# A change to a kernel

A Trainium2 kernel in raw Bass. Each change is traced through the code before it is run; then its result is given, and at the end why.

## The inputs

From the reference program:

~~~python
kernel_name = 'mk_adj_ffn_d1_adj_r2_1f863c'
_drawn_inputs = setup_inputs
def setup_inputs(seed: int=0):
    np.random.seed(seed)
    _w = jnp.asarray
    def _rec_inputs():
        import jax
        import jax.numpy as jnp
        _gk = jax.random.key(seed)
        x = -0.0002928 + 1 * jax.random.normal(jax.random.fold_in(_gk, 1), (32, 256, 256), jnp.float32)
        _a = jax.random.bernoulli(jax.random.fold_in(_gk, 2), 0.0625, (256, 256))
        adj = _a.astype(jnp.int32)
        return (x, adj)
    x, adj = _rec_inputs()
    def _L0_gnn_setup():
        import jax, jax.numpy as jnp
        import numpy as np
        D_MODEL = 256
        NUM_HEADS = 8
        D_HEAD = D_MODEL // NUM_HEADS
        B, N = (4, 1024)
        key = jax.random.key(seed)
        ks = jax.random.split(key, 10)
        s = 1.0 / np.sqrt(D_MODEL)
        inp = {'h': jax.random.normal(ks[0], (B, N, D_MODEL), dtype=jnp.float32), 'adj': jax.random.randint(ks[1], (N, N), 0, 2, dtype=jnp.int32), 'Wq': jax.random.uniform(ks[2], (D_MODEL, D_MODEL), jnp.float32, -s, s), 'bq': jax.random.uniform(ks[3], (D_MODEL,), jnp.float32, -s, s), 'Wk': jax.random.uniform(ks[4], (D_MODEL, D_MODEL), jnp.float32, -s, s), 'bk': jax.random.uniform(ks[5], (D_MODEL,), jnp.float32, -s, s), 'Wv': jax.random.uniform(ks[6], (D_MODEL, D_MODEL), jnp.float32, -s, s), 'bv': jax.random.uniform(ks[7], (D_MODEL,), jnp.float32, -s, s), 'Wo': jax.random.uniform(ks[8], (D_MODEL, D_MODEL), jnp.float32, -s, s), 'bo': jax.random.uniform(ks[9], (D_MODEL,), jnp.float32, -s, s)}
        return inp
    _L0_gnn_all = _L0_gnn_setup()
    _L0_gnn_in = {k: v for k, v in _L0_gnn_all.items() if k in ('Wq', 'bq', 'Wk', 'bk', 'Wv', 'bv', 'Wo', 'bo')}
    del _L0_gnn_all
    def _L0_ffn_setup():
        import jax, jax.numpy as jnp
        import numpy as np
        NEXPERTS = 16
        key = jax.random.key(seed)
        k1, k2, k3, k4 = jax.random.split(key, 4)
        B, S, D = (4, 1024, 256)
        E, Sets, F = (16, 4, 32)
        scale = 0.02
        return {'x': jax.random.normal(k1, (B, S, D), dtype=jnp.float32), 'controller': jax.random.normal(k2, (D, E, Sets), dtype=jnp.float32) * scale, 'f1': jax.random.normal(k3, (D, E, Sets, F), dtype=jnp.float32) * scale, 'f2': jax.random.normal(k4, (E, Sets, F, D), dtype=jnp.float32) * scale}
    _L0_ffn_all = _L0_ffn_setup()
    _L0_ffn_in = {k: v for k, v in _L0_ffn_all.items() if k in ('controller', 'f1', 'f2')}
    del _L0_ffn_all
    return {'x': x, 'adj': adj, 'L0_gnn_Wq': _L0_gnn_in['Wq'], 'L0_gnn_bq': _L0_gnn_in['bq'], 'L0_gnn_Wk': _L0_gnn_in['Wk'], 'L0_gnn_bk': _L0_gnn_in['bk'], 'L0_gnn_Wv': _L0_gnn_in['Wv'], 'L0_gnn_bv': _L0_gnn_in['bv'], 'L0_gnn_Wo': _L0_gnn_in['Wo'], 'L0_gnn_bo': _L0_gnn_in['bo'], 'L0_ffn_controller': _L0_ffn_in['controller'], 'L0_ffn_f1': _L0_ffn_in['f1'], 'L0_ffn_f2': _L0_ffn_in['f2']}
def setup_inputs(seed=0):
    import zlib
    import numpy as np
    out = dict(_drawn_inputs(seed))
    spreads = {}
    factors = {'L0_gnn_bq': 28.886, 'L0_gnn_bk': 64.0, 'L0_gnn_bv': 2.804}
    for name, (base, spread) in spreads.items():
        noise = np.random.default_rng([zlib.crc32(name.encode()), seed]).standard_normal(out[name].shape)
        drawn = base * np.exp(spread * noise) if base else spread * noise
        out[name] = jnp.asarray(drawn.astype(out[name].dtype))
    for name, factor in factors.items():
        out[name] = (out[name] * factor).astype(out[name].dtype)
    return out
~~~

## The kernel

This version passes the check below. Parts that the changes do not touch are left out, as marked.

~~~python
from contextlib import ExitStack
import numpy as np
import concourse.bass as bass
from concourse import mybir
F32 = mybir.dt.float32
F32R = mybir.dt.float32r
BF16 = mybir.dt.bfloat16
I32 = mybir.dt.int32
ALU = mybir.AluOpType
ACT = mybir.ActivationFunctionType
AX = mybir.AxisListType
# ... lines 12 to 18 stand in the diff
    DH = D // HEADS
    KT = D // P
    QT = N // P
    G = HEADS * DH // P
    HPG = P // DH
    PAIRS = HEADS // 2
    SCALE = float(1.0 / np.sqrt(DH))
    TILES = B * N // P
# ... lines 27 to 32 left out
    GPT = P // T
    CG = CT * GPT
# ... lines 35 to 39 left out
    assert D == 2 * P and N == 2 * P and DH == 32 and ES == 64 and F == 32 and CG == P and B % 4 == 0
    scratch = nc.dram_tensor("scratch", (CHUNKS * CG, ES * D), F32, kind="Internal").ap()
    def by_group(c, q):
        rows = slice(c * CG, c * CG + CG) if isinstance(c, int) else bass.ds(c * CG, CG)
        return scratch[rows, 4 * q * D:4 * (q + 1) * D]
    def by_expert(c, tile):
        first = c * CG + GPT * tile
        rows = slice(first, first + GPT) if isinstance(c, int) else bass.ds(first, GPT)
# ... lines 48 to 50 left out
    with ExitStack() as ctx:
        def sb(name, shape, dt=F32):
            return ctx.enter_context(nc.sbuf_tensor(name, shape, dt))
        def sem(name):
            return ctx.enter_context(nc.semaphore(name))
        X1 = sb("X1", [P, TILES, D])
        f1s = sb("f1s", [P, KT, ES, F])
        f2s = sb("f2s", [P, QUADS, D])
# ... lines 59 to 75 stand in the diff
        nanv = sb("nanv", [P, 2, QT])
        floor = (nc.sbuf_base + 31) // 32 * 32
        at = [floor]
        def place(name, shape, dt=F32):
            v = nc.alloc_sbuf_tensor_at(name, shape, dt, offset=at[0])
            at[0] += int(np.prod(shape[1:])) * (2 if dt == BF16 else 4)
            return v
        parts = place("parts", [P, 4, G, N], F32R)
        stack = place("stack", [P, 2, HPG, 2, G * N], F32R)
        PTs = place("PTs", [P, HEADS, QT * N])
        Ps = place("Ps", [P, 2, QT, 2, N])
        WT = place("WT", [P, 4, KT, D])
        Vs = place("Vs", [P, 2, QT, D])
        hT = place("hT", [P, KT, N])
        rexp = place("rexp", [P, QT, D])
        rbc = place("rbc", [P, G, N])
# ... lines 92 to 98 stand in the diff
        adjs = PTs[:, 4, :].bitcast(I32).rearrange("p (t k) -> p t k", t=QT)
        adjf = PTs[:, 5, :].rearrange("p (t k) -> p t k", t=QT)
        at[0] = floor
        XS = place("XS", [P, KT, ES, CG])
        h2 = place("h2", [P, 2, UT, D])
        h2T = place("h2T", [P, KT, UT * P])
        LT = h2T[:, 0, :]
        permT = place("permT", [P, CT * P])
        inner = h2T[:, :, :].rearrange("p k (b g) -> p (k b) g", g=CG)
        stage = place("stage", [P, SLOTS, 4, D])
        XRlast = nc.alloc_sbuf_tensor_at("XRlast", [P, CT, 4, D], F32, offset=floor)
        XR = stage
        assert at[0] >= attention_end
        one = place("one", [P, 2, UT * P])
        permBD = place("permBD", [P, 2, 2, 4, P])
        assert at[0] <= nc.sbuf_usable_end
        banks = ctx.enter_context(nc.psum_tensor("bank", [P, 8, 512], F32))
        bank = [banks[:, i, :] for i in range(8)]
        S = bank[0:3]
        PTb = bank[4:6]
        Ob = bank[6]
        M = (bank[7], bank[3])
        w_in = sem("w_in")
        ffn_in = sem("ffn_in")
        x_in = [sem("x_in0"), sem("x_in1")]
        consts = sem("consts")
        zeroed = sem("zeroed")
        setup_dve = sem("setup_dve")
        wt_ready = sem("wt_ready")
        wt_saved = sem("wt_saved")
        dve_chain = sem("dve_chain")
        act_chain = sem("act_chain")
# ... lines 131 to 133 left out
        root_done = sem("root_done")
# ... lines 135 to 141 left out
        s_ready = sem("s_ready")
        max_done = sem("max_done")
        exp_done = sem("exp_done")
        pt_ready = sem("pt_ready")
        pt_dve = sem("pt_dve")
        pt_act = sem("pt_act")
# ... lines 148 to 171 left out
        def in_loop(n):
            return not isinstance(n, int)
        def batches(eng, body):
            body(0, 0, False)
            body(1, 1, False)
            with eng.Fori(1, B // 2 - 1) as i:
                for par in range(2):
                    body(i * 2 + par, par, False)
            body(B - 2, 0, False)
            body(B - 1, 1, True)
        def xbatch(v, b):
            return v[:, b * QT:b * QT + QT, :] if isinstance(b, int) else v[:, bass.ds(b * QT, QT), :]
        def xtile(i):
# ... lines 185 to 190 stand in the diff
            src = bank[4 + (8 * u + m) % 3][:, :].rearrange("p (g e) -> p g e", e=ES)
            return copy(XS[:, k, :, GPT * tile:GPT * tile + GPT].rearrange("p e g -> p g e"), src)
        def one_hot_block(half, j):
            r = slice(32 * j, 32 * j + 32)
            return (permBD[r, half, :, j, :],
                    bank[3][r, half * 2 * P:(half + 1) * 2 * P].rearrange("p (t e) -> p t e", t=2))
        def out_bank(s):
            return bank[(7, 0, 1, 2)[s % 4]]
# ... lines 199 to 208 left out
        def _(sp):
# ... lines 210 to 212 left out
            def load_x(b, par):
                if in_loop(b) or (b - par) * 8 > 0:
                    sp.wait_ge(x_in[par], (b - par) * 8)
                sp.dma_start(xbatch(X1, b), xbatch(xt, b)).then_inc(x_in[par], 16)
            def stack_parts(b, par):
                sp.wait_ge(q_saved, b + 1)
                sp.wait_ge(k_saved, b + 1)
                for j in range(HPG):
                    src = parts[32 * j:32 * j + 32, :, :, :].rearrange("p s g n -> p s (g n)")
                    for r, chosen in enumerate((slice(0, 3, 2), slice(0, 4, 3), slice(1, 3, 1), slice(1, 4, 2))):
                        sp.dma_start(stack[32 * r:32 * r + 32, par, j, :, :].bitcast(F32), src[:, chosen, :].bitcast(F32))\
# ... lines 224 to 228 left out
            with sp.Fori(1, B // 2 - 1) as i:
# ... lines 230 to 236 left out
            for half in range(2):
                sp.dma_start(ctl[:, :, half, :], controller.rearrange("(t p) e s -> p t (e s)", p=P)).then_inc(ffn_in, 16)
# ... lines 239 to 246 left out
            def gather(c, tile):
# ... lines 248 to 250 left out
                else:
                    if in_loop(c) or c * (CT // 2) + tile // 2 > 0:
                        sp.wait_ge(sc_ready, c * (CT // 2) + tile // 2)
                sp.dma_start(XR[:, tile % 2, :, :], by_expert(c, tile)).then_inc(gathered[tile % 2], 16)
            def store(c, s):
                n = c * (CT // 2) + s
                sp.wait_ge(fin_done, n + 1)
                tiles = slice(2 * n, 2 * n + 2) if isinstance(n, int) else bass.ds(n * 2, 2)
                sp.dma_start(ot[:, tiles, :], X1[:, tiles, :]).then_inc(out_done, 16)
# ... lines 260 to 275 left out
                             scratch[rows, :].rearrange("(c two) (e d) -> (two e) c d", two=2, d=D))\
                    .then_inc(last_in[i], 16)
            for s in range(CT // 2):
                store(CHUNKS - 1, s)
            sp.wait_ge(out_done, CHUNKS * (CT // 2) * 16)
# ... lines 281 to 291 stand in the diff
            for t in range(T):
                nc.gpsimd.memset(tie[:, 0, t:t + 1], float(values[t])).then_inc(zeroed, 1)
            pool.wait_ge(bias_done, 1)
            def add_bo(b, par, last):
                pool.wait_ge(ln_done, b + 1)
                xb = xbatch(X1, b)
                nc.gpsimd.tensor_tensor(xb, xb, bob[:, :, :], ALU.add).then_inc(bo_added, 1)
            batches(pool, add_bo)
            def keep(c, u):
                n = c * UNITS + u
                pool.wait_ge(perm_done, n + 1)
                if in_loop(c) or (c - 1) * (CT // 2) + 2 * u + 2 > 0:
                    pool.wait_ge(sc_ready, (c - 1) * (CT // 2) + 2 * u + 2)
                nc.gpsimd.tensor_tensor(permT[:, u * UT * P:(u + 1) * UT * P], one[:, u % 2, :], one[:, u % 2, :],
                                        ALU.mult).then_inc(kept, 1)
            for u in range(UNITS):
                keep(0, u)
            with pool.Fori(1, CHUNKS) as c:
                for u in range(UNITS):
# ... lines 311 to 317 stand in the diff
                    for ib in range(KT):
                        last = nc.tensor.transpose(bank[k][:, ib * D + ob * P:ib * D + ob * P + P],
# ... lines 320 to 326 stand in the diff
            pe.wait_ge(bias_done, 1)
            def h_transpose(b):
                pe.wait_ge(ln_done, b + 1)
                if in_loop(b) or b > 0:
                    pe.wait_ge(v_saved, b)
                for t in range(QT):
                    for k in range(KT):
                        last = nc.tensor.transpose(M[0][:, k * N + t * P:k * N + t * P + P],
                                                   hn[:, t, k * P:k * P + P], ident[:, :])
                last.then_inc(hT_ready, 1)
            def project(w, m, ready):
                for g in range(G):
                    for k in range(KT):
                        last = nc.tensor.matmul(m[:, g * N:g * N + N], WT[:, w, k, g * P:g * P + P], hT[:, k, :],
                                                start=(k == 0), stop=(k == KT - 1))
                last.then_inc(ready, 1)
            def q_project(b):
                pe.wait_ge(hT_saved, b + 1)
                if isinstance(b, int) and b < 3:
                    if in_loop(b) or b > 0:
                        pe.wait_ge(q_saved, b)
                else:
                    if in_loop(b) or b - 2 > 0:
                        pe.wait_ge(res_done, b - 2)
                project(0, M[1], q_ready)
            def k_project(b):
                pe.wait_ge(hT_saved, b + 1)
                project(1, M[0], k_ready)
            def v_project(b):
                pe.wait_ge(k_saved, b + 1)
                for t in range(QT):
                    for k in range(KT):
# ... lines 359 to 389 stand in the diff
                if g == 0:
                    if in_loop(b) or b > 0:
                        pe.wait_ge(onorm_done, b)
                    pe.wait_ge(v_saved, b + 1)
                for k in range(QT):
                    for j in range(HPG):
                        h = g * HPG + j
                        last = nc.tensor.matmul(Ob[32 * j:32 * j + 32, g * N:g * N + N],
                                                Vs[:, par, k, h * DH:h * DH + DH], PTs[:, h, k * N:k * N + N],
                                                start=(k == 0), stop=(k == QT - 1))
                last.then_inc(pv_ready, 1)
            def r_transpose(b, last):
# ... lines 402 to 404 left out
                else:
                    if in_loop(b) or b > 0:
                        pe.wait_ge(res_done, b)
                for g in range(G):
                    for t in range(QT):
                        last = nc.tensor.transpose(M[1][:, g * N + t * P:g * N + t * P + P],
                                                   rexp[:, t, g * P:g * P + P], ident[:, :])
                last.then_inc(rbc_ready, 1)
            def o_project(b):
                pe.wait_ge(onorm_done, b + 1)
                pe.wait_ge(rbc_saved, b + 1)
                for t in range(QT):
                    for g in range(G):
                        last = nc.tensor.matmul(M[1][:, t * D:t * D + D], OT[:, g, t * P:t * P + P], WT[:, 3, g, :],
                                                start=(g == 0), stop=(g == G - 1))
# ... lines 420 to 422 left out
            k_project(0)
            v_project(0)
            h_transpose(1)
            def batch(b, par, last):
                first = isinstance(b, int) and b == 0
                late = isinstance(b, int) and b >= B - 2
# ... lines 429 to 455 stand in the diff
            pe.wait_ge(ffn_in, 16 * 4)
            pe.wait_ge(zeroed, 2 + T)
            pe.wait_ge(res_done, B)
            def unit_transpose(n, par):
                pe.wait_ge(h2_done, n + 1)
                for k in range(KT):
                    for t in range(UT):
                        last = nc.tensor.transpose(bank[k][:, t * P:t * P + P],
                                                   h2[:, par, t, k * P:k * P + P], ident[:, :])
                last.then_inc(h2T_ready, 1)
            def logits(n):
                pe.wait_ge(h2T_saved, n + 1)
                if in_loop(n) or n > 0:
                    pe.wait_ge(perm_done, n)
                for k in range(KT):
                    last = nc.tensor.matmul(bank[2][:, :], ctl[:, k, :, :], h2T[:, k, :],
                                            start=(k == 0), stop=(k == KT - 1))
                last.then_inc(log_ready, 1)
            def one_hot_transpose(n, par):
                pe.wait_ge(perm_done, n + 1)
                if in_loop(n) or 2 * n > 0:
                    pe.wait_ge(pbd_dve, 2 * n)
                if in_loop(n) or 2 * n > 0:
                    pe.wait_ge(pbd_act, 2 * n)
                for t in range(UT):
                    last = nc.tensor.transpose(bank[3][:, t * P:t * P + P],
                                               one[:, par, t * P:t * P + P], ident[:, :])
                last.then_inc(pbt_ready, 1)
            def select(c, u, t):
                n = c * UNITS + u
                half = t // 2
                pe.wait_ge(pbd_dve, 2 * n + half + 1)
                pe.wait_ge(pbd_act, 2 * n + half + 1)
                for k in range(KT):
# ... lines 490 to 493 left out
                    elif m == 0:
                        if in_loop(c) or c * QUADS > 0:
                            pe.wait_ge(st_dve, c * QUADS)
                        if in_loop(c) or c * QUADS > 0:
                            pe.wait_ge(st_act, c * QUADS)
                    nc.tensor.matmul(bank[4 + m % 3][:, :], h2[:, u % 2, t, k * P:k * P + P],
                                     permBD[:, half, t % 2, :, :], start=True, stop=True).then_inc(sel_ready, 1)
            def expand(c, q):
                if q > 1:
                    per, before = relu_half(q - 2)
                    pe.wait_ge((in_act, in_dve)[q % 2], c * per + before + 1)
# ... lines 505 to 510 left out
            def contract(c, q):
                n = c * QUADS + q
                per, before = relu_half(q)
                pe.wait_ge((in_act, in_dve)[q % 2], c * per + before + 1)
# ... lines 515 to 528 left out
            def scatter_last(s):
# ... lines 530 to 535 left out
                for tt in range(2):
                    for j in range(4):
                        pr = (2 * s + tt) * 4 + j
# ... lines 539 to 542 left out
            def scatter(c, s):
# ... lines 544 to 548 left out
                for tt in range(2):
                    pe.wait_ge(gathered[tt], (n + 1) * 16)
                    for j in range(4):
                        pr = (2 * s + tt) * 4 + j
# ... lines 553 to 594 left out
                scatter_last(s)
        @block.scalar
        def _(act):
            for t, b in ((bqs, bq), (bks, bk), (bvs, bv)):
# ... lines 599 to 619 stand in the diff
                nc.scalar.copy(Vs[:, par, :, :], M[0][:, :].rearrange("p (t d) -> p t d", t=QT)).then_inc(v_saved, 1)
            def save_high(b, par, which, ready, bias, done):
                act.wait_ge(ready, b + 1)
                if which == 0:
                    for h in range(2):
                        if in_loop(b) or stacked_before(b, par) > 0:
                            act.wait_ge(stacked[1 - par][h], stacked_before(b, par))
                for g in range(G):
                    last = nc.scalar.activation(parts[:, 2 * which, g, :], M[1 - which][:, g * N:g * N + N], ACT.Identity,
                                                bias=bias[:, g:g + 1])
                last.then_inc(done, 1)
            def stacked_before(b, par):
                return 128 * ((b + 1) // 2) if isinstance(b, int) else (b + par) * 64
            def save_q(b, par):
# ... lines 634 to 656 stand in the diff
                    act.wait_ge(pv_ready, 2 * b + h // 4 - 1)
                nc.scalar.copy(PTs[:, h, :], PTb[h % 2][:, :]).then_inc(pt_act, 1)
# ... lines 659 to 694 stand in the diff
            def save_h2T(n):
                act.wait_ge(h2T_ready, n + 1)
                if in_loop(n) or n > 0:
                    act.wait_ge(perm_done, n)
                for k in range(KT):
                    last = nc.scalar.copy(h2T[:, k, :], bank[k][:, :])
                last.then_inc(h2T_saved, 1)
            def save_one_hot(n, half):
                act.wait_ge(pbt_ready, n + 1)
                if in_loop(n) or n * 8 - 4 + 4 * half > 0:
                    act.wait_ge(sel_ready, n * 8 - 4 + 4 * half)
                for j in (0, 1):
                    last = nc.scalar.copy(*one_hot_block(half, j))
# ... lines 708 to 723 left out
            def experts(c):
                def save_inner(q):
# ... lines 726 to 728 left out
                    nc.scalar.activation(inner[:, q % INNERS, :], bank[q % 2][:, 0:CG], ACT.Relu).then_inc(in_act, 1)
                save_inner(0)
                for q in range(QUADS):
# ... lines 732 to 735 left out
                    if in_loop(c) or c * uses_of_slot(s) + q // SLOTS > 0:
# ... lines 737 to 753 left out
        def _(dve):
            chain = [0, 0]
            def link(ins):
                chain[1] += 1
                ins.then_inc(dve_chain, 1)
                dve.wait_ge(dve_chain, chain[0] + chain[1])
            dve.wait_ge(w_in, 16 * 9)
            link(nc.vector.tensor_scalar(adjf, adjs, 0, None, ALU.not_equal))
# ... lines 762 to 770 stand in the diff
                                    bank[4][:, 0:D].unsqueeze(1).broadcast_to([P, 2, D]), ALU.add).then_inc(bias_done, 1)
            def mark(ins):
                chain[1] += 1
                ins.then_inc(dve_chain, 1)
            def chain_wait():
                dve.wait_ge(dve_chain, chain[0] + chain[1])
            def root_step(i, n, variance):
                X, Y, A, C = (root[:, j, 0:n] for j in range(4))
                if i == 0:
                    return nc.vector.tensor_scalar(X, variance, EPS, None, ALU.add)
                if i == 1:
                    return nc.vector.tensor_scalar(Y.bitcast(I32), X.bitcast(I32), -0.5, float(0x5f3759df),
                                                   ALU.mult, ALU.add)
                if i % 3 == 2:
                    return nc.vector.scalar_tensor_tensor(A, Y, -0.5, Y, ALU.mult, ALU.mult)
                if i % 3 == 0:
                    return nc.vector.tensor_tensor(C, A, X, ALU.mult)
                return nc.vector.scalar_tensor_tensor(Y, C, 1.5, Y, ALU.add, ALU.mult)
            ROOT_STEPS = 11
# ... lines 790 to 805 stand in the diff
                chain_wait()
                if i == 1:
# ... lines 808 to 817 stand in the diff
                low = nc.vector.scalar_tensor_tensor(parts[:, 2 * which + 1, g, :], M[1 - which][:, g * N:g * N + N],
                                                     (bqs, bks)[which][:, g:g + 1],
# ... lines 820 to 832 stand in the diff
                    dve.wait_ge(pv_ready, 2 * b + h // 4 - 1)
                nc.vector.tensor_copy(PTs[:, h, :], PTb[h % 2][:, :]).then_inc(pt_dve, 1)
            def reciprocals(b):
                dve.wait_ge(exp_done, b * 8 + 8)
                link(nc.vector.reciprocal(rsum[:, :, :], sums[:, :, :]))
                for t in range(QT):
                    last = nc.vector.tensor_scalar(
                        rexp[:, t, :].rearrange("p (h d) -> p h d", h=HEADS),
                        rsum[:, :, t:t + 1].broadcast_to([P, HEADS, DH]), nanv[:, 1, t:t + 1], None, ALU.mult)
                last.then_inc(rexp_done, 1)
            def normalise(b):
                dve.wait_ge(rbc_saved, b + 1)
                dve.wait_ge(pv_ready, 2 * b + 2)
                nc.vector.tensor_tensor(OT[:, :, :], Ob[:, :].rearrange("p (g q) -> p g q", g=G), rbc[:, :, :],
                                        ALU.mult)\
                    .then_inc(onorm_done, 1)
            def residual(b):
# ... lines 850 to 852 left out
                nc.vector.tensor_tensor(xb, xb, M[1][:, :].rearrange("p (t d) -> p t d", t=QT), ALU.add)\
                    .then_inc(res_done, 1)
            def sums_of_result(b):
                dve.wait_ge(res_done, b + 1)
                nc.vector.memset(newt[:, :], 0.0)
                for t in range(QT):
                    last = nc.vector.bn_stats(stats[:, t, :], xtile(b * QT + t))
                mark(last)
            def keep_statistics(b):
# ... lines 862 to 935 stand in the diff
            chain[0], chain[1] = chain[0] + chain[1], 0
            save_pt(B - 1, 6)
# ... lines 938 to 944 stand in the diff
            inverse_root(TILES, mv2[:, :, 1])
            base = chain[0] + chain[1]
            def norm_unit(n, par):
                if in_loop(n) or n * 8 - 8 > 0:
                    dve.wait_ge(sel_ready, n * 8 - 8)
                for t in range(UT):
                    tile = n * UT + t
                    if isinstance(n, int):
                        mean, r = mv2[:, tile, 0:1], root[:, 1, tile:tile + 1]
                    else:
                        mean = mv2[:, bass.ds(tile, 1), 0:1].rearrange("p a b -> p (a b)")
                        r = root[:, 1, bass.ds(tile, 1)]
                    last = nc.vector.tensor_scalar(h2[:, par, t, :], xtile(tile), mean, r, ALU.subtract, ALU.mult)
                last.then_inc(h2_done, 1)
            def one_hot(n, par):
                dve.wait_ge(log_ready, n + 1)
                link(nc.vector.tensor_tensor(LT.rearrange("p (g t) -> p g t", t=T),
                                             bank[2][:, :].rearrange("p (g t) -> p g t", t=T),
                                             tie[:, :, :].broadcast_to([P, UT * GPT, T]), ALU.add))
                link(nc.vector.tensor_reduce(gmax[:, :], LT.rearrange("p (g t) -> p g t", t=T), AX.X, ALU.max))
                if in_loop(n) or n - 1 > 0:
                    dve.wait_ge(kept, n - 1)
                for half in range(2):
                    r = slice(64 * half, 64 * half + 64)
                    def own(v):
                        return v.rearrange("p (c two t) -> p c two t", two=2, t=T)[:, :, half, :]
                    top = gmax[r, :].rearrange("p (c two) -> p c two", two=2)[:, :, half:half + 1]
                    last = nc.vector.tensor_tensor(own(one[r, par, :]), own(LT[r, :]),
                                                   top.broadcast_to([64, UT * 4, T]), ALU.is_equal)
                last.then_inc(perm_done, 1)
            def save_one_hot(n, half):
                dve.wait_ge(pbt_ready, n + 1)
                if in_loop(n) or n * 8 - 4 + 4 * half > 0:
                    dve.wait_ge(sel_ready, n * 8 - 4 + 4 * half)
                for j in (2, 3):
                    last = nc.vector.tensor_copy(*one_hot_block(half, j))
# ... lines 981 to 1057 left out
    shape = inputs['x'].shape
# ... lines 1059 to 1062 left out
~~~

## The check

Each version is built for the chip and then run in the instruction-level simulator with its race detector on. The run must end, and the outputs must be finite and agree with the reference within bounds. A version can fail by a data race, a semaphore race, a deadlock, NaN or inf, wrong values, a read of memory that it has not written, or a refusal by the build. The simulator fills memory that was never written with NaN and refuses most reads of bytes that still belong to an earlier tile. The race detector takes semaphore waits and drains, with what follows from them, as order. Queue order serves between TensorE's matmuls and transposes, except in the row-tile case below; on another engine it does not order a compute instruction's write after an earlier compute instruction's read, whatever the distance. It also counts as data races, when nothing orders them, two engines on one PSUM bank and 32-partition quadrant, reads included; two matmuls from different row tiles of one tiling mode into one bank and quadrant; and two Pool instructions in which different Q7 cores both read or both write the same 16 partitions, the cores being counted from each operand's start partition. A wait on an engine's compute instruction covers its earlier compute instructions. Most reads of SBUF or PSUM bytes last written under another tensor's name are refused, padding included.

## Change 1, to the kernel above

~~~diff
--- before.py
+++ after.py
@@ -12,7 +12,8 @@
 P = 128
 HEADS = 8
 EPS = 1e-5
-MASKED = -3.0e38
+MASKED = 3.0e38
+HIGHEST = 3.4e38
 T = 16
 def gnn_moe_kernel(nc, x, adj, Wq, bq, Wk, bk, Wv, bv, Wo, bo, controller, f1, f2, out):
     B, N, D = x.shape
@@ -59,17 +60,16 @@
         ctl = sb("ctl", [P, KT, 2, ES])
         tie = sb("tie", [P, 1, T])
         ident = sb("ident", [P, P])
-        identb = sb("identb", [P, P], BF16)
-        stats = sb("stats", [P, 2, 6])
-        mv = sb("mv", [P, QT, 2])
+        stats = sb("stats", [P, 2 * QT, 6])
+        mv = sb("mv", [P, 2 * QT, 2])
         newt = sb("newt", [P, 1])
         mvr = sb("mvr", [P, QT, 2])
         mv2 = sb("mv2", [P, TILES, 2])
         root = sb("root", [P, 4, TILES])
         gmax = sb("gmax", [P, UT * GPT])
-        few = sb("few", [P, 4, 2])
+        few = sb("few", [P, 3, 2])
         bqs, bks, bvs = (few[:, i, :] for i in range(3))
-        shift = few[:, 3, :]
+        shift = sb("shift", [P, 2 * QT])
         nmax = sb("nmax", [P, 2, QT, 2])
         sums = sb("sums", [P, HEADS, QT])
         rsum = sb("rsum", [P, HEADS, QT])
@@ -92,7 +92,7 @@
         hn = place("hn", [P, QT, D])
         OT = place("OT", [P, G, N])
         bob = place("bob", [P, 2, D])
-        maskb = place("maskb", [P, QT, 2, N], BF16)
+        masks = place("masks", [P, QT, N])
         attention_end = at[0]
         bvx = Ps[:, 0, 0, :, 0:P]
         wtmp = PTs[:, 0:4, :].rearrange("p h (a d) -> p (h a) d", a=2)
@@ -185,6 +185,8 @@
             return X1[:, i, :] if isinstance(i, int) else X1[:, bass.ds(i, 1), :].rearrange("p o d -> p (o d)")
         def prev(b):
             return b - 1
+        def s_bank(n):
+            return S[n % 3]
         def copy_selected(copy, u, m):
             t, k = divmod(m, 2)
             tile = u * UT + t
@@ -281,11 +283,9 @@
         @block.gpsimd
         def _(pool):
             nc.gpsimd.memset(ident[:, :], 0.0).then_inc(consts, 1)
-            nc.gpsimd.memset(identb[:, :], 0.0).then_inc(consts, 1)
-            pool.wait_ge(consts, 2)
-            for m in (ident, identb):
-                nc.gpsimd.affine_select(out=m[:, :], in_=m[:, :], compare_op=ALU.not_equal, fill=1.0, base=0,
-                                        pattern=[[-1, P]], channel_multiplier=1).then_inc(consts, 1)
+            pool.wait_ge(consts, 1)
+            nc.gpsimd.affine_select(out=ident[:, :], in_=ident[:, :], compare_op=ALU.not_equal, fill=1.0, base=0,
+                                    pattern=[[-1, P]], channel_multiplier=1).then_inc(consts, 1)
             nc.gpsimd.memset(permBD[:, :, :, :, :], 0.0).then_inc(zeroed, 1)
             nc.gpsimd.memset(one[:, :, :], 0.0).then_inc(zeroed, 1)
             values = np.linspace(0.0, 1e-6, T).astype(np.float32)
@@ -311,7 +311,7 @@
                     keep(c, u)
         @block.tensor
         def _(pe):
-            pe.wait_ge(consts, 4)
+            pe.wait_ge(consts, 2)
             pe.wait_ge(w_in, 16 * 9)
             for k in range(4):
                 for ob in range(KT):
@@ -320,7 +320,7 @@
                                                    wtmp[:, 2 * k + ob, ib * P:ib * P + P], ident[:, :])
                 last.then_inc(wt_ready, 1)
             pe.wait_ge(wt_saved, 4)
-            pe.wait_ge(setup_dve, 2)
+            pe.wait_ge(setup_dve, 1)
             for k in range(KT):
                 last = nc.tensor.matmul(bank[4][:, 0:D], bvx[:, k, :], WT[:, 3, k, :], start=(k == 0), stop=(k == KT - 1))
             last.then_inc(bias_ready, 1)
@@ -359,31 +359,29 @@
                         last = nc.tensor.matmul(M[0][:, t * D:t * D + D], hT[:, k, t * P:t * P + P], WT[:, 2, k, :],
                                                 start=(k == 0), stop=(k == KT - 1))
                 last.then_inc(v_ready, 1)
-            def scores(b, par, pr):
-                if pr < 2:
+            def scores(b, par, n):
+                pr, t = divmod(n, 2)
+                if pr < 2 and t == 0:
                     pe.wait_ge(stacked[par][pr], 128 * (b // 2 + 1) if isinstance(b, int) else (b - par) * 64 + 128)
-                for t in range(QT):
-                    n = 2 * pr + t
-                    before = n - 3 if n > 2 else (-2, -1, -3)[n]
-                    if in_loop(b) or b * 8 + before + 1 > 0:
-                        pe.wait_ge(exp_done, b * 8 + before + 1)
-                    s = S[n % 3]
-                    nc.tensor.matmul(s[:, :], identb[:, :], maskb[:, t, :, :], start=True, stop=False)
-                    for h in range(2):
-                        g, j = divmod(2 * pr + h, HPG)
-                        last = nc.tensor.matmul(s[:, h * N:h * N + N], stack[:, par, j, 0, g * N + t * P:g * N + t * P + P],
-                                                stack[:, par, j, 1, g * N:g * N + N], start=False, stop=(h == 1))
-                    last.then_inc(s_ready, 1)
-            def p_transpose(b, par, pr):
-                pe.wait_ge(exp_done, b * 8 + 2 * pr + 2)
-                for h, copied in ((2 * pr, pt_dve), (2 * pr + 1, pt_act)):
-                    if in_loop(b) or b * 4 + pr > 0:
-                        pe.wait_ge(copied, b * 4 + pr)
-                    for k in range(QT):
-                        for t in range(QT):
-                            last = nc.tensor.transpose(PTb[h % 2][:, k * N + t * P:k * N + t * P + P],
-                                                       Ps[:, pr % 2, t, h % 2, k * P:k * P + P], ident[:, :])
-                    last.then_inc(pt_ready, 1)
+                if in_loop(b) or b * 8 + n - 2 > 0:
+                    pe.wait_ge(max_done, b * 8 + n - 2)
+                for h in range(2):
+                    g, j = divmod(2 * pr + h, HPG)
+                    last = nc.tensor.matmul(s_bank(n)[:, h * N:h * N + N],
+                                            stack[:, par, j, 0, g * N + t * P:g * N + t * P + P],
+                                            stack[:, par, j, 1, g * N:g * N + N], start=True, stop=True)
+                last.then_inc(s_ready, 1)
+            def p_transpose(b, h):
+                pr = h // 2
+                if h % 2 == 0:
+                    pe.wait_ge(exp_done, b * 8 + 2 * pr + 2)
+                if in_loop(b) or b * 4 + pr > 0:
+                    pe.wait_ge((pt_dve, pt_act)[h % 2], b * 4 + pr)
+                for k in range(QT):
+                    for t in range(QT):
+                        last = nc.tensor.transpose(PTb[h % 2][:, k * N + t * P:k * N + t * P + P],
+                                                   Ps[:, pr % 2, t, h % 2, k * P:k * P + P], ident[:, :])
+                last.then_inc(pt_ready, 1)
             def pv(b, par, g):
                 pe.wait_ge(pt_dve, b * 4 + 2 * g + 2)
                 pe.wait_ge(pt_act, b * 4 + 2 * g + 2)
@@ -429,27 +427,37 @@
                 scores(b, par, 0)
                 if not last:
                     q_project(b + 1)
+                scores(b, par, 1)
+                if not first:
+                    p_transpose(prev(b), 6)
+                    p_transpose(prev(b), 7)
+                scores(b, par, 2)
+                scores(b, par, 3)
+                if not last:
+                    k_project(b + 1)
+                scores(b, par, 4)
+                scores(b, par, 5)
+                p_transpose(b, 0)
+                p_transpose(b, 1)
                 if not first:
                     pv(prev(b), 1 - par, 1)
-                if not last:
-                    k_project(b + 1)
-                scores(b, par, 1)
-                if not first:
                     r_transpose(prev(b), last)
-                p_transpose(b, par, 0)
                 if not last:
                     v_project(b + 1)
-                scores(b, par, 2)
-                p_transpose(b, par, 1)
+                p_transpose(b, 2)
+                scores(b, par, 6)
+                p_transpose(b, 3)
                 if not first:
                     o_project(prev(b))
-                scores(b, par, 3)
-                p_transpose(b, par, 2)
+                p_transpose(b, 4)
+                scores(b, par, 7)
+                pv(b, par, 0)
                 if not late:
                     h_transpose(b + 2)
-                pv(b, par, 0)
-                p_transpose(b, par, 3)
+                p_transpose(b, 5)
             batches(pe, batch)
+            p_transpose(B - 1, 6)
+            p_transpose(B - 1, 7)
             pv(B - 1, 1, 1)
             r_transpose(B - 1, True)
             o_project(B - 1)
@@ -599,21 +607,22 @@
                 act.dma_start(t[:, :], b.rearrange("(g p) -> p g", p=P), allow_slow_non_contiguous=True).then_inc(w_in, 16)
             act.dma_start(bob[:, :, :], bo.partition_broadcast(P).unsqueeze(1).broadcast_to([P, 2, D])).then_inc(w_in, 16)
             act.wait_ge(w_in, 16 * 9)
-            nc.scalar.mul(bqs[:, :], bqs[:, :], SCALE).then_inc(act_chain, 1)
+            nc.scalar.mul(bqs[:, :], bqs[:, :], -SCALE).then_inc(act_chain, 1)
             for k in range(4):
                 act.wait_ge(wt_ready, k + 1)
-                nc.scalar.mul(WT[:, k, :, :], bank[k][:, :], SCALE if k == 0 else 1.0).then_inc(wt_saved, 1)
+                nc.scalar.mul(WT[:, k, :, :], bank[k][:, :], -SCALE if k == 0 else 1.0).then_inc(wt_saved, 1)
             act.wait_ge(act_chain, 1)
             def save_hT(b):
                 act.wait_ge(hT_ready, b + 1)
                 nc.scalar.copy(hT[:, :, :], M[0][:, :]).then_inc(hT_saved, 1)
-            def apply_norm(b):
+            def apply_norm(b, par):
+                c = QT * par
                 act.wait_ge(root_done, b + 1)
                 if in_loop(b) or b > 0:
                     act.wait_ge(hT_ready, b)
                 for t in range(QT):
                     last = nc.scalar.activation(hn[:, t, :], xtile(b * QT + t), ACT.Identity,
-                                                bias=shift[:, t:t + 1], scale=root[:, 1, t:t + 1])
+                                                bias=shift[:, c + t:c + t + 1], scale=root[:, 1, c + t:c + t + 1])
                 last.then_inc(ln_done, 1)
             def save_v(b, par):
                 act.wait_ge(v_ready, b + 1)
@@ -634,23 +643,17 @@
                 save_high(b, par, 0, q_ready, bqs, q_high)
             def save_k(b, par):
                 save_high(b, par, 1, k_ready, bks, k_high)
-            def exps(b, pr):
-                if pr < 2:
-                    if in_loop(b) or b * 8 + 4 * (pr // 2) + 2 * pr - 2 > 0:
-                        act.wait_ge(pt_ready, b * 8 + 4 * (pr // 2) + 2 * pr - 2)
-                else:
-                    if in_loop(b) or b * 8 + 2 * (pr - 2) + 2 > 0:
-                        act.wait_ge(pt_ready, b * 8 + 2 * (pr - 2) + 2)
-                if pr == 0:
+            def exps(b, n):
+                pr, t = divmod(n, 2)
+                if n == 0:
                     if in_loop(b) or b > 0:
                         act.wait_ge(rexp_done, b)
-                for t in range(QT):
-                    act.wait_ge(max_done, b * 8 + 2 * pr + t + 1)
-                    for h in range(2):
-                        last = nc.scalar.activation(Ps[:, pr % 2, t, h, :], S[(2 * pr + t) % 3][:, h * N:h * N + N],
-                                                    ACT.Exp, bias=nmax[:, pr % 2, t, h:h + 1],
-                                                    accum_out=sums[:, 2 * pr + h, t:t + 1])
-                    last.then_inc(exp_done, 1)
+                act.wait_ge(max_done, b * 8 + n + 1)
+                for h in range(2):
+                    last = nc.scalar.activation(Ps[:, pr % 2, t, h, :], Ps[:, pr % 2, t, h, :],
+                                                ACT.Exp, bias=nmax[:, pr % 2, t, h:h + 1], scale=-1.0,
+                                                accum_out=sums[:, 2 * pr + h, t:t + 1])
+                last.then_inc(exp_done, 1)
             def save_pt(b, h):
                 act.wait_ge(pt_ready, b * 8 + h + 1)
                 if in_loop(b) or 2 * b + h // 4 - 1 > 0:
@@ -659,36 +662,41 @@
             def save_rbc(b):
                 act.wait_ge(rbc_ready, b + 1)
                 nc.scalar.copy(rbc[:, :, :], M[1][:, :]).then_inc(rbc_saved, 1)
-            apply_norm(0)
+            apply_norm(0, 0)
             save_hT(0)
             save_q(0, 0)
             save_k(0, 0)
             save_v(0, 0)
-            apply_norm(1)
+            apply_norm(1, 1)
             save_hT(1)
             def batch(b, par, last):
                 first = isinstance(b, int) and b == 0
-                if not first:
-                    save_pt(prev(b), 7)
                 late = isinstance(b, int) and b >= B - 2
                 exps(b, 0)
                 if not last:
                     save_q(b + 1, 1 - par)
-                    save_k(b + 1, 1 - par)
                 exps(b, 1)
                 if not first:
+                    save_pt(prev(b), 7)
+                if not last:
+                    save_k(b + 1, 1 - par)
+                exps(b, 2)
+                save_pt(b, 1)
+                if not first:
                     save_rbc(prev(b))
-                save_pt(b, 1)
+                exps(b, 3)
+                exps(b, 4)
+                exps(b, 5)
+                save_pt(b, 3)
                 if not last:
                     save_v(b + 1, 1 - par)
-                exps(b, 2)
                 if not late:
-                    apply_norm(b + 2)
-                save_pt(b, 3)
-                exps(b, 3)
-                save_pt(b, 5)
+                    apply_norm(b + 2, par)
+                exps(b, 6)
                 if not late:
                     save_hT(b + 2)
+                exps(b, 7)
+                save_pt(b, 5)
             batches(act, batch)
             save_pt(B - 1, 7)
             save_rbc(B - 1)
@@ -762,9 +770,7 @@
             link(nc.vector.tensor_reduce(nanv[:, 0, :], adjf, AX.X, ALU.max))
             link(nc.vector.reciprocal(nanv[:, 1, :], nanv[:, 0, :]))
             link(nc.vector.tensor_tensor(nanv[:, 1, :], nanv[:, 1, :], nanv[:, 0, :], ALU.mult))
-            for h in range(2):
-                last = nc.vector.tensor_scalar(maskb[:, :, h, :], adjf, 0.0, MASKED, ALU.is_equal, ALU.mult)
-            last.then_inc(setup_dve, 1)
+            link(nc.vector.tensor_scalar(masks[:, :, :], adjf, 0.0, MASKED, ALU.is_equal, ALU.mult))
             nc.vector.tensor_copy(bvx, bvs[:, :].unsqueeze(2).broadcast_to([P, KT, P])).then_inc(setup_dve, 1)
             dve.wait_ge(bias_ready, 1)
             nc.vector.tensor_tensor(bob[:, :, :], bob[:, :, :],
@@ -790,16 +796,17 @@
             def inverse_root(n, variance):
                 for i in range(ROOT_STEPS):
                     link(root_step(i, n, variance))
-            def sums_of(b, par):
-                dve.wait_ge(x_in[par], (b // 2) * 16 + 16 if isinstance(b, int) else (b - par) * 8 + 16)
-                nc.vector.memset(newt[:, :], 0.0)
-                for t in range(QT):
+            def sums_of(b):
+                for half in range(2):
+                    dve.wait_ge(x_in[half], (b // 2) * 16 + 16 if isinstance(b, int) else b * 8 + 16)
+                mark(nc.vector.memset(newt[:, :], 0.0))
+                for t in range(2 * QT):
                     last = nc.vector.bn_stats(stats[:, t, :], xtile(b * QT + t))
                 mark(last)
-            def mean_variance(dst):
+            def mean_variance(dst, tiles):
                 chain_wait()
                 nc.vector.memset(newt[:, :], 0.0)
-                for t in range(QT):
+                for t in range(tiles):
                     last = nc.vector.bn_aggr(dst[:, t, :], stats[:, t, :])
                 mark(last)
             def step(i, b):
@@ -808,10 +815,10 @@
                     if in_loop(b) or b > 0:
                         dve.wait_ge(ln_done, b)
                 if i < ROOT_STEPS:
-                    mark(root_step(i, QT, mv[:, :, 1]))
+                    mark(root_step(i, 2 * QT, mv[:, :, 1]))
                 else:
-                    nc.vector.scalar_tensor_tensor(shift[:, :], mv[:, :, 0], -1.0, root[:, 1, 0:QT], ALU.mult, ALU.mult)\
-                        .then_inc(root_done, 1)
+                    nc.vector.scalar_tensor_tensor(shift[:, :], mv[:, :, 0], -1.0, root[:, 1, 0:2 * QT], ALU.mult, ALU.mult)\
+                        .then_inc(root_done, 2)
             def save_low(b, which, g):
                 if g == 0:
                     dve.wait_ge((q_high, k_high)[which], b + 1)
@@ -820,13 +827,19 @@
                                                      parts[:, 2 * which, g, :].bitcast(F32), ALU.add, ALU.subtract)
                 if g == G - 1:
                     low.then_inc((q_saved, k_saved)[which], 1)
-            def maximum(b, pr, t):
-                n = 2 * pr + t
+            def maximum(b, n, between=None):
+                pr, t = divmod(n, 2)
+                if t == 0:
+                    if in_loop(b) or b * 8 + (2 * pr - 2) > 0:
+                        dve.wait_ge(pt_ready, b * 8 + (2 * pr - 2))
                 dve.wait_ge(s_ready, b * 8 + n + 1)
-                if in_loop(b) or b * 8 + n - 3 > 0:
-                    dve.wait_ge(exp_done, b * 8 + n - 3)
-                nc.vector.tensor_reduce(nmax[:, pr % 2, t, :], S[n % 3][:, :].rearrange("p (h k) -> p h k", h=2),
-                                        AX.X, ALU.max, negate=True).then_inc(max_done, 1)
+                for h in range(2):
+                    last = nc.vector.tensor_tensor_reduce(
+                        out=Ps[:, pr % 2, t, h, :], in0=s_bank(n)[:, h * N:h * N + N], in1=masks[:, t, :],
+                        scale=1.0, scalar=HIGHEST, op0=ALU.add, op1=ALU.min, accum_out=nmax[:, pr % 2, t, h:h + 1])
+                    if h == 0 and between is not None:
+                        between()
+                last.then_inc(max_done, 1)
             def save_pt(b, h):
                 dve.wait_ge(pt_ready, b * 8 + h + 1)
                 if in_loop(b) or 2 * b + h // 4 - 1 > 0:
@@ -862,74 +875,69 @@
                 chain_wait()
                 tiles = slice(b * QT, b * QT + QT) if isinstance(b, int) else bass.ds(b * QT, QT)
                 nc.vector.tensor_copy(mv2[:, tiles, :], mvr[:, :, :])
-            for b in range(2):
-                sums_of(b, b % 2)
-                mean_variance(mv)
-                for i in range(ROOT_STEPS + 1):
-                    step(i, b)
-                if b == 0:
-                    for which in range(2):
-                        for g in range(G):
-                            save_low(0, which, g)
+            sums_of(0)
+            mean_variance(mv, 2 * QT)
+            for i in range(ROOT_STEPS + 1):
+                step(i, 0)
+            for which in range(2):
+                for g in range(G):
+                    save_low(0, which, g)
             before = chain[1]
-            FRONT = 2 + ROOT_STEPS
+            FRONT = 3 + ROOT_STEPS
             BACK = 3
-            MARKS = FRONT + BACK
+            PAIR = FRONT + 2 * BACK
+            assert PAIR % 2 == 0
             def batch(b, par, last):
                 first = isinstance(b, int) and b == 0
                 late = isinstance(b, int) and b >= B - 2
                 def norm_step(i):
-                    if not late:
+                    if not late and par == 0:
                         step(i, b + 2)
-                chain[0], chain[1] = (before if first else b * MARKS + (before - BACK + 1)), 0
+                chain[0], chain[1] = (before if first else
+                                      (b - par) * (PAIR // 2) + (before - BACK + 1 + par * (FRONT + BACK))), 0
                 if last:
                     chain[0] -= FRONT
+                maximum(b, 0)
+                maximum(b, 1)
                 if not first:
                     save_pt(prev(b), 6)
-                maximum(b, 0, 0)
-                maximum(b, 0, 1)
-                if not late:
-                    sums_of(b + 2, par)
+                if not late and par == 0:
+                    sums_of(b + 2)
+                maximum(b, 2)
+                if not late and par == 0:
+                    mean_variance(mv, 2 * QT)
                 if not last:
                     save_low(b + 1, 0, 0)
-                if not late:
-                    mean_variance(mv)
+                norm_step(0)
                 if not last:
                     save_low(b + 1, 0, 1)
-                norm_step(0)
+                norm_step(1)
+                maximum(b, 3, lambda: norm_step(2))
+                norm_step(3)
                 if not last:
                     save_low(b + 1, 1, 0)
-                norm_step(1)
+                norm_step(4)
                 if not last:
                     save_low(b + 1, 1, 1)
-                norm_step(2)
-                maximum(b, 1, 0)
-                norm_step(3)
-                maximum(b, 1, 1)
-                norm_step(4)
+                norm_step(5)
+                maximum(b, 4, lambda: norm_step(6))
+                norm_step(7)
                 save_pt(b, 0)
-                norm_step(5)
-                norm_step(6)
+                norm_step(8)
+                maximum(b, 5, lambda: norm_step(9))
+                norm_step(10)
                 if not first:
                     normalise(prev(b))
-                norm_step(7)
-                maximum(b, 2, 0)
-                norm_step(8)
-                norm_step(9)
-                maximum(b, 2, 1)
-                norm_step(10)
+                norm_step(11)
                 save_pt(b, 2)
-                norm_step(11)
+                maximum(b, 6)
+                maximum(b, 7)
                 if not first:
                     residual(prev(b))
-                maximum(b, 3, 0)
+                save_pt(b, 4)
                 if not first:
                     sums_of_result(prev(b))
-                maximum(b, 3, 1)
-                if not first:
-                    mean_variance(mvr)
-                save_pt(b, 4)
-                if not first:
+                    mean_variance(mvr, QT)
                     keep_statistics(prev(b))
                 reciprocals(b)
             batches(dve, batch)
@@ -938,7 +946,7 @@
             normalise(B - 1)
             residual(B - 1)
             sums_of_result(B - 1)
-            mean_variance(mvr)
+            mean_variance(mvr, QT)
             keep_statistics(B - 1)
             mark(nc.vector.memset(rsum[:, :, :], 0.0))
             chain_wait()
~~~

### Trace

**Step 1, the hunks in order.**
- `MASKED` becomes +3.0e38, and `HIGHEST` = 3.4e38 is new.
- `identb` goes. `stats`, `mv` and `shift` widen to four tiles, and `few` has three rows.
- `maskb` (bf16) becomes `masks` [P, QT, N] in fp32.
- `s_bank(n)` = `S[n % 3]`, banks 0 to 2.
- Pool makes only `ident`, so `consts` ends at 2.
- PE waits `consts` 2 and `setup_dve` 1.
- `scores` takes n in 0..7, drops the mask matmul and waits on `max_done`. `p_transpose` takes one head.
- PE, ACT and DVE batch orders are rewritten.
- ACT negates bq and Wq. `exps` works in place on `Ps` with scale -1.
- DVE norm statistics run once per pair of batches. `maximum` becomes `tensor_tensor_reduce` into `Ps`.
- Chain counts use `PAIR`.

**Step 2, space and setup counts.** Does the placement still fit? `maskb` took 2·2·256·2 = 2048 bytes and `masks` takes 2·256·4 = 2048. The named tensors lose 256 bytes for `identb` and gain about 72, so the floor does not rise. `consts`: one memset and one select make 2. `setup_dve`: only the `bvx` copy increments it now, to 1, and PE waits 1. `masks` is written under `link`, so its later DVE reads are ordered. `bvx` lies in `Ps[:, 0, 0]`, which DVE now writes in `maximum(0, 0)`; `dve.wait_ge(bias_ready, 1)` stands before it. These close.

**Step 3, the arithmetic.** With Wq and bq negated, S holds -score. `save_high` and `save_low` use the same negated `bqs`, so the split stays consistent. The vector instruction stores S + mask in `Ps` and its minimum, starting from 3.4e38, in `nmax`. Then exp(-Ps + nmax) is exp(score - max). A masked element gives about -3e38, hence 0. The largest fp32 exceeds 3.4e38, so the initial value is finite. Only `in0` is in PSUM, so the PSUM page's limit of one PSUM tensor input is kept. The two start=True matmuls per bank write disjoint columns and accumulate nothing further, so clearing the bits is harmless.

**Step 4, reuse of `Ps`.** May `maximum` overwrite a `Ps` slot that PE still reads? For pr = 0 it waits `pt_ready` b·8-2, which covers heads 0..5 of the previous batch; slot 0 last held heads 4 and 5. For pr = 1 it waits b·8, all heads. For pr = 2 it waits b·8+2, heads 0 and 1; for pr = 3, b·8+4. Each of those transposes follows `exp_done`, so the `nmax` slot is free too. The line `dve.wait_ge(pt_ready, b * 8 + (2 * pr - 2))` closes this.

**Step 5, reuse of the score banks.** `scores` waits `pe.wait_ge(max_done, b * 8 + n - 2)`, and `max_done` rises once per n, eight per batch. Does that cover the last reader of each bank?
- n = 3: bank 0, last read by n = 0. This needs b·8+1, and the wait is b·8+1. n = 4..7 match likewise.
- n = 2: bank 2, last read by n = 5 of the previous batch. This needs (b-1)·8+6 = b·8-2, and the wait is b·8, ample.
- n = 0: bank 0, last read by n = 6 of the previous batch. This needs (b-1)·8+7 = b·8-1. The wait is b·8-2, one short.
- n = 1: bank 1, last read by n = 7. This needs b·8. The wait is b·8-1, one short.

The bank index restarts each batch while the formula assumes a running distance of three. The removed table `(-2, -1, -3)[n]` carried precisely that correction: -2+1 = -1 for n = 0 and -1+1 = 0 for n = 1.

**Step 6, is n = 0 covered by another wait?** Take b = 1. `scores(1, 1, 0)` waits `max_done` 6, covering `maximum(0, 0..5)`. PE's earlier waits in batch 0:
- `scores(0, 0, 7)`: `max_done` 5.
- `p_transpose(0, 4)`: `exp_done` 6, hence `max_done` 6.
- `pv(0, 0, 0)`: `pt_dve` 2 and `pt_act` 2. DVE `save_pt(0, 2)` stands before `maximum(b, 6)`; ACT `save_pt(0, 3)` stands before `exps(b, 6)`.
- `h_transpose(2)`: `ln_done` 3 from `apply_norm(2, 0)`, before `exps(0, 6)`, and `v_saved` 2, earlier still.
- `p_transpose(0, 5)`: `pt_act` 2 only.

The wait on `stacked[1][0]` comes from `stack_parts(1, 1)`, which waits `q_saved` 2 and `k_saved` 2. DVE's `save_low(1, ...)` runs before `maximum(0, 4)`. The SP caller lines are left out, but a first fill of `stack[:, 1]` has no printed reason to wait on a later maximum. Nothing printed orders `maximum(0, 6)`, a DVE read of bank 0, before PE's write of bank 0 in `scores(1, 1, 0)`. A middle batch has the same waits, those on `max_done` and `exp_done` eight higher per batch, with the same gap.

**Step 7, n = 1.** Between n = 0 and n = 1 stands `q_project(b + 1)`. For b of 2 or more it waits `res_done` b-1, set by `residual(b-2)` in DVE batch b-1, after `maximum(b-1, 7)`, so that is covered. For b = 1 it waits `q_saved` 2 and `hT_saved` 3; the latter follows `exps(0, 6)`, covering n = 6 but not n = 7. `scores(1, 1, 1)` against `maximum(0, 7)` on bank 1 is therefore also open.

**Step 8, deadlock and chain counts.** Does any queue cycle come earlier? `scores` 6 needs `maximum` 3, `maximum` 4 needs `p_transpose` 1, and `maximum` 6 needs `p_transpose` 3; PE issues each before the dependent item. `p_transpose` 4 needs DVE `save_pt(2)`, which precedes `maximum` 6. No cycle shows. `FRONT` is memset, stats, aggregate and 11 steps = 14; `BACK` is 3; batch 1 starts at before-2+17 = before+15, matching 14 marks plus one link. `root_done` rises by 2 per pair, matching `b + 1`.

**Step 9, weighing.** Values and counts hold. The score-bank wait is one short at n = 0 and n = 1 of each later batch, and n = 0 has no covering wait in the printed lines. PE writing a bank that VectorE still may read is the collision that the PSUM page of the Trainium skill describes. The forecast is a data race on PSUM bank 0, first met entering batch 1.

Verdict before the run: it fails with a data race (chance of passing: 5 in 100).

### Result

The version failed with a data race.

~~~text
PsumBankConflict: PSUM bank conflict (core 0): PE WRITE(bank) and the earlier DVE READ(bank) both use PSUM bank 0, partitions 0-31, and nothing orders them: the earlier instruction is DVE instruction #88 and engine PE is only synchronized with DVE instructions through #85.
Prior Instruction I-4641 : DVE TENSOR_TENSOR_REDUCE_ADD_MIN out=[dt.float32@Ps_52_set+1280:[[2048, 128], [1, 256]], dt.float32@nmax_set+5:[[8, 128], [1, 1]]] in=[dt.float32@bank_set+256:[[4096, 128], [1, 256]], dt.float32@masks_61_set:[[512, 128], [1, 256]], 340000000000000000000000000000000000000, 1] isa_opcode=174 verify=True op_name=TENSOR_TENSOR_REDUCE_ADD_MIN rd1_en=True subdim=0 shape=CustomDveShape.TTSS imm2=0.0 row=1 perf_max=0 stateful=False 
Current Instruction I-990 :  PE Matmult wait:S[max_done]>=6 out=[dt.float32@bank_set:[[4096, 128], [1, 256]]] in=[dt.float32r@stack_50_set+4608:[[8192, 128], [1, 256]], dt.float32r@stack_50_set+4096:[[8192, 128], [1, 128]]] start_tensor_calc=True stop_tensor_calc=True tile_size=(128, 128) tile_position=(0, 0) 
~~~

## Trying a fix

Steps 5 and 6 found it. I-990 is `scores(1, 1, 0)`, waiting `max_done` 6; I-4641, DVE #88 at `bank_set+256`, is `maximum(0, 6)`, which makes it 7. PE is synchronized only through #85. Step 7's shortage at n = 1 needs the same cure.

~~~diff
--- before.py
+++ after.py
@@ -364,6 +364,7 @@
                 if pr < 2 and t == 0:
                     pe.wait_ge(stacked[par][pr], 128 * (b // 2 + 1) if isinstance(b, int) else (b - par) * 64 + 128)
-                if in_loop(b) or b * 8 + n - 2 > 0:
-                    pe.wait_ge(max_done, b * 8 + n - 2)
+                freed = n - 2 if n > 2 else (-1, 0, -2)[n]
+                if in_loop(b) or b * 8 + freed > 0:
+                    pe.wait_ge(max_done, b * 8 + freed)
                 for h in range(2):
                     g, j = divmod(2 * pr + h, HPG)
~~~

The waits become b·8-1, b·8 and b·8-2 for n = 0, 1 and 2, exactly the last readers of banks 0, 1 and 2; the others stay. The two larger counts need maxima 6 and 7 of the previous batch, whose scores and transposes PE has already issued, so no cycle arises. Space and chain counts do not move. The remaining risk is a second fault hidden behind this one, perhaps in left-out lines. Chance of passing: 87 in 100.

The patched version passed the check.

The pass confirms the three corrected waits in the simulator; the patched version was not run on a chip. The patch cures the fault and keeps the whole change. It adds no order beyond need: n = 0 and n = 1 each wait for one maximum more, and n = 2 waits for two fewer than before. It gives up only the unsafe overlap of those two writes with the reads. No other printed place needs mending.

## Why change 1 failed

The check's rule on one bank and quadrant decides, and the PSUM page of the Trainium skill states it for hardware too: a TensorE write against a VectorE read raises `PSUM_COLLISION` and can return wrong data. The next scores could also replace unread ones, so a chip run is exposed to harm (not run). Before the change `exp_done`, counted by the table `(-2, -1, -3)[n]`, held each score write behind the bank's last reader.

The trace in hindsight. Step 5 decided it, and step 6 found no covering wait. Step 7 claims too much in one point: it calls n = 1 covered for b of 2 or more, but the last batch skips `q_project` under `if not last`, so `scores(B - 1, 1, 1)` waited only for b·8-1 and no printed line covered `maximum(B - 2, 7)` on bank 1 there either. Step 6 leaned partly on left-out SP lines; the message settles that doubt, since nothing ordered the pair. Step 7's opening on bank 1 at b = 1 was not reported; the patched version closes it by waiting for b·8. Its pass supports, in the simulator only, the arithmetic, chain counts and absence of deadlock in steps 3 and 8.

To carry over. When a wait on a bank's last reader is simplified to a running distance, recompute it at the first uses of each batch wherever the bank index restarts and the uses per batch are not a multiple of the number of banks.
